# A change to a kernel

A Trainium2 kernel in raw Bass. Each change is traced through the code before it is run; then its result is given, and at the end why.

## The inputs

From the reference program:

~~~python
kernel_name = 'mk_pixart_seq_d2_seqx_r8_73e909'
~~~

The reference program's inputs, by name, type and shape:

~~~text
x: float32 [2, 512, 128]
ctx_1024: float32 [2, 77, 128]
cond_1024: float32 [2, 128]
L0_xcond_ln1_g: float32 [128]
L0_xcond_ln1_b: float32 [128]
L0_xcond_aff1_w: float32 [128, 256]
L0_xcond_aff1_b: float32 [256]
L0_xcond_ln2_g: float32 [128]
L0_xcond_ln2_b: float32 [128]
L0_xcond_aff2_w: float32 [128, 256]
L0_xcond_aff2_b: float32 [256]
L0_xcond_sa_qw: float32 [128, 128]
L0_xcond_sa_qb: float32 [128]
L0_xcond_sa_kw: float32 [128, 128]
L0_xcond_sa_kb: float32 [128]
L0_xcond_sa_vw: float32 [128, 128]
L0_xcond_sa_vb: float32 [128]
L0_xcond_sa_ow: float32 [128, 128]
L0_xcond_sa_ob: float32 [128]
L0_xcond_ca_qw: float32 [128, 128]
L0_xcond_ca_qb: float32 [128]
L0_xcond_ca_kw: float32 [128, 128]
L0_xcond_ca_kb: float32 [128]
L0_xcond_ca_vw: float32 [128, 128]
L0_xcond_ca_vb: float32 [128]
L0_xcond_ca_ow: float32 [128, 128]
L0_xcond_ca_ob: float32 [128]
L0_xcond_ffn_w1: float32 [128, 512]
L0_xcond_ffn_b1: float32 [512]
L0_xcond_ffn_w2: float32 [512, 128]
L0_xcond_ffn_b2: float32 [128]
L1_xcond_ln_gamma: float32 [128]
L1_xcond_ln_beta: float32 [128]
L1_xcond_Wq: float32 [128, 128]
L1_xcond_Wk: float32 [128, 128]
L1_xcond_Wv: float32 [128, 128]
L1_xcond_router_W: float32 [384, 3]
L1_xcond_router_b: float32 [3]
L1_xcond_e_w1: float32 [3, 384, 256]
L1_xcond_e_b1: float32 [3, 256]
L1_xcond_e_w2: float32 [3, 256, 128]
L1_xcond_e_b2: float32 [3, 128]
L1_xcond_gate_w1: float32 [384, 128]
L1_xcond_gate_b1: float32 [128]
L1_xcond_gate_w2: float32 [128, 128]
L1_xcond_gate_b2: float32 [128]
L1_xcond_out_w: float32 [128, 128]
L1_xcond_out_b: float32 [128]
~~~

## The kernel

This version passes the check below. Parts that the changes do not touch are left out, as marked.

~~~python
from contextlib import ExitStack
import concourse.bass as bass
from concourse import mybir
F32 = mybir.dt.float32
BF16 = mybir.dt.bfloat16
ALU = mybir.AluOpType
ACT = mybir.ActivationFunctionType
AX = mybir.AxisListType
B, L, D = 2, 512, 128
H, DH = 16, 8
LC = 77
DFF = 512
P = 128
QT = L // P
E, RH = 3, 256
RC = RH // P
NE = E * RC + 1
NF = DFF // P
EPS = 1e-5
SCALE = 1.0 / (DH ** 0.5)
SCALE1 = D ** -0.5
HEADS = 4
GROUPS = H // HEADS
PARTS = 3
Q_RUNS = [(0, 3), (1, 2), (2, 1)]
K_RUNS = [(None, 3), (None, 2), (None, 1)]
STACK_DMAS = 16 * 3
STRIP_DMAS = 16 * 2
STACK = 6 * DH
STRIP = 64
VECTORS = [("ln1_g", 1), ("ln1_b", 1), ("aff1_b", 2), ("ln2_g", 1), ("ln2_b", 1), ("aff2_b", 2),
           ("sa_qb", 1), ("sa_kb", 1), ("sa_vb", 1), ("sa_ob", 1), ("ca_qb", 1), ("ca_kb", 1),
           ("ca_vb", 1), ("ca_ob", 1), ("ffn_b1", DFF // P), ("ffn_b2", 1), ("ln_gamma", 1),
           ("ln_beta", 1), ("e_b1", E * RC), ("gate_b1", 1), ("gate_b2", 1), ("out_b", 1),
           ("cond", B)]
EARLY = [("vec", sum(n for _, n in VECTORS)), ("aff1_w", 2 * D), ("sa_qw", D), ("sa_kw", D),
         ("sa_vw", D)]
LATE = [("ctxT", B * LC), ("ca_kw", D), ("ca_vw", D), ("Wk", D), ("WqT", D), ("Wv", D),
        ("sa_ow", D), ("ca_qw", D), ("ca_ow", D), ("aff2_w", 2 * D), ("ffn_w1", DFF),
        ("ffn_w2", DFF), ("router_W", 3 * E), ("e_w1", 3 * E * RH), ("e_w2", E * RC * D),
        ("gate_w1", 3 * D), ("gate_w2", D), ("out_w", D)]
def places(fields):
    at, out = 0, {}
    for name, n in fields:
        out[name] = at
        at += n
    return out, at
VEC_AT, _ = places(VECTORS)
EARLY_AT, EARLY_N = places(EARLY)
LATE_AT, LATE_N = places(LATE)
SELF, CROSS = 0, 1
TWO_ONES = 1 + 0x3F80 / 2 ** 23
EVENTS = (4 * QT, 4)
WARM = 8
ROUND = ("M", 0, 1, "M", "V", "M", 2, "M", 3)
WITH_V = ROUND.index("V")
RING = GROUPS
def plan():
    steps = []
    units = [(kind, b, g) for kind in (SELF, CROSS) for b in range(B) for g in range(GROUPS)]
    rounds = [(u, kt) for u in units for kt in range(QT if u[0] == SELF else 1)]
    todo = [(u, e) for u in units for e in range(EVENTS[u[0]])]
    due = {}
    reach = 2 * GROUPS
    def maxima(last_unit):
        if todo and units.index(todo[0][0]) < last_unit:
            u, e = todo.pop(0)
            steps.append(("maxima", u, e))
            if e == EVENTS[u[0]] - 1:
                steps.append(("split",) + u)
    def put(n, place, step):
        due.setdefault((n, place), []).append(step)
    def flush():
        for where in sorted(due):
            steps.extend(step for step in due[where] if step[0] != "reach")
        due.clear()
    for _ in range(EVENTS[SELF]):
        maxima(1)
    steps.append(("mrows",) + units[0])
    for _ in range(WARM):
        maxima(2)
        steps.append(("warm",))
    for n, (unit, kt) in enumerate(rounds):
        kind, b, g = unit
        at = units.index(unit)
        last = kt == (QT if kind == SELF else 1) - 1
        if unit == (CROSS, 1, 0):
            steps.append(("values",) + rounds[n - 1] + (n - 1,))
            flush()
            few = EVENTS[CROSS] // 2
            for step in (("norm", 0, 0), ("norm_back", 0, 0)):
                steps.append(step)
                for _ in range(2 * few):
                    maxima(len(units))
            for k in range(2 * GROUPS - 4):
                for _ in range(few):
                    maxima(len(units))
                if k % 2 == 1:
                    steps.append(("mrows", CROSS, 1, k // 2))
            steps += [("ffn1", 0, c) for c in range(NF)]
            steps += [("mrows", CROSS, 1, k) for k in range((2 * GROUPS - 4) // 2, GROUPS)]
            for c in range(NF):
                put(n + c // 2, WITH_V - 1 + 2 * (c % 2), ("ffn2", 0, c))
            put(n + 2, 0, ("norm", 1, 0))
            put(n + 3, len(ROUND) - 1, ("norm_back", 1, 0))
        if kind == SELF and kt == 2 and units[at + 1][0] == SELF:
            put(n, WITH_V + 1, ("mrows",) + units[at + 1])
        if unit == (SELF, 1, GROUPS - 1):
            put(n, WITH_V + 1, ("mrows", CROSS, 0, kt))
        if last and g % 2 == 1:
            r = g // 2
            put(n + 1, WITH_V + 1, ("gather", kind, b, r))
            put(n + 2, 0, ("natural", kind, b, r))
            put(n + 2, 1, ("normalise", kind, b, r))
            if r == 1:
                put(n + 2, WITH_V + 2, ("turn", kind, b))
                put(n + 3, WITH_V - 1, ("project", kind, b))
                put(n + 3, WITH_V, ("residual", kind, b))
                if kind == SELF:
                    put(n + 3, len(ROUND) - 1, ("queries", b))
                    put(n + 4, 1, ("rests", b))
                    put(n + 5, len(ROUND) - 1, ("reach", (3 + b) * GROUPS))
        for place, token in enumerate(ROUND):
            for step in due.pop((n, place), []):
                if step[0] == "reach":
                    reach = step[1]
                else:
                    steps.append(step)
            if token == "M":
                maxima(reach)
            elif token == "V" and n and unit != (CROSS, 1, 0):
                steps.append(("values",) + rounds[n - 1] + (n - 1,))
            elif token == "V":
                if n == 0:
                    steps.extend([("warm",)] * 2)
            else:
                steps.append(("scores", unit, kt, n, token))
                steps.append(("exps", unit, kt, n, token))
    steps += [("values",) + rounds[-1] + (len(rounds) - 1,), ("gather", CROSS, 1, 1)]
    steps += [("context", 0), ("natural", CROSS, 1, 1), ("hidden_x", 0, 0), ("normalise", CROSS, 1, 1)]
    steps += [("turn", CROSS, 1), ("hidden_x", 0, 1), ("context_probs", 0), ("project", CROSS, 1), ("residual", CROSS, 1)]
    steps += [("context_value", 0), ("norm", 0, 1)]
    steps += [("hidden_ev", 0, 0), ("router", 0), ("hidden_ev", 0, 1)]
    steps += hidden(0, 2, 3)
    steps += [("norm_back", 0, 1), ("router_probs", 0)]
    steps += hidden(0, 3, NE)
    steps += [("ffn1", 1, c) for c in range(NF)] + [("spread", 0)]
    steps += [("ffn2", 1, c) for c in range(NF)] + [("norm", 1, 1)]
    steps += [("combine", 0, c) for c in range(4)] + [("norm_back", 1, 1)]
    steps += [("combine", 0, c) for c in range(4, E * RC)] + [("context", 1), ("routed", 0), ("out", 0)]
    steps += [("hidden_x", 1, 0), ("context_probs", 1), ("hidden_x", 1, 1), ("context_value", 1)]
    steps += [("hidden_ev", 1, 0), ("router", 1), ("hidden_ev", 1, 1)]
    steps += hidden(1, 2, 4) + [("router_probs", 1)] + hidden(1, 4, NE)
    steps += [("spread", 1)] + [("combine", 1, c) for c in range(E * RC)] + [("routed", 1), ("out", 1)]
    return steps
def hidden(b, first, end):
    return [(half, b, c) for c in range(first, end) for half in ("hidden_x", "hidden_ev")]
def counts(steps):
    seen, out = {}, []
    for s in steps:
        k = s[0]
        out.append(seen.get(k, 0))
        seen[k] = out[-1] + 1
    return out
def block_program(nc, x_nat, x_T, early, late, router_b, e_b2, out_T):
    steps = plan()
    nth = counts(steps)
    TURNS = {"mrows": "mT_out", "natural": "o_out", "turn": "oT_out", "project": "x_out",
             "queries": "rest_qx"}
    bank_reader, before = [], None
    for st, n in zip(steps, nth):
        bank_reader.append(before)
        if st[0] in TURNS:
            before = (TURNS[st[0]], n + 1)
    event_at, ev = {}, 0
    for s in steps:
        if s[0] == "maxima":
# ... lines 178 to 181 left out
    ROUNDS = sum(s[0] == "scores" for s in steps) // HEADS
# ... lines 183 to 186 left out
    with ExitStack() as ctx:
        def sb(name, shape, dt=F32):
            return ctx.enter_context(nc.sbuf_tensor(name, shape, dt))
        def psum(name, shape, dt=F32):
            return ctx.enter_context(nc.psum_tensor(name, shape, dt))
        def sem(name):
            return ctx.enter_context(nc.semaphore(name))
# ... lines 194 to 210 left out
        normed = sb("normed", [P, B * QT, D])
        xnT = sb("xnT", [P, B, L])
        QS = sb("QS", [P, B, H // 2, L], BF16)
        KS = sb("KS", [P, B, H // 2, L], BF16)
        QX = sb("QX", [P, B, H // 2, L], BF16)
        KX = sb("KX", [P, H // 2, B * LC], BF16)
# ... lines 217 to 220 left out
        VS = sb("VS", [P, B * QT, H, 32])
        VX = sb("VX", [LC, B, H, 32])
        PT = sb("PT", [P, 2, HEADS, L])
# ... lines 224 to 227 left out
        U = sb("U", [P, 2, L])
        rden = sb("rden", [P, 2, QT, 8])
        O = sb("O", [P, QT, D])
        OT = sb("OT", [P, L])
# ... lines 232 to 234 left out
        v1 = sb("v1", [LC, B, D])
        hbias = sb("hbias", [P, E * RC + 1, B])
        rbias = sb("rbias", [P, B, E])
        hT = VS[:, :, :, :].rearrange("p (b a) h c -> p b (a h c)", b=B).rearrange("p b (f t) -> p b f t", t=L)
# ... lines 239 to 242 left out
        p1T = sb("p1T", [LC, B, L])
        evT = sb("evT", [P, B, L])
        lg = sb("lg", [P, B, QT, E])
        rmx = sb("rmx", [P, B, QT])
        rsum = sb("rsum", [P, B, QT])
        rrec = sb("rrec", [P, B, QT])
        prT = sb("prT", [E, B, L])
        eh = sb("eh", [P, B, E * RC + 1, L])
        rtT = PT[:, 0, 0:2, :]
        gT = PT[:, 0, 2:4, :]
        dT = PT[:, 1, 0:2, :]
        S = psum("S", [P, 3, 512])
        ST = psum("ST", [P, 3, 512])
        UP = psum("UP", [P, 512])
        MB = psum("MB", [P, 512])
        MB16 = MB[:, :].bitcast(BF16)
        def bank(b, i):
            n = 4 * b + i
            if n < 4:
                return ST[:, n, :] if n < 3 else S[:, 2, :]
            return [S[:, 0, :], S[:, 1, :], UP[:, :], MB[:, :]][n - 4]
        def mlp_bank(b, c):
            return S[:, c % 2, :] if b == 0 else bank(b, c)
        def mlp_out_bank(b):
            return S[:, 0, :] if b == 0 else bank(b, 3)
        def norm_bank(site, b, i):
            return S[:, i, :] if (site, b) == (1, 0) else bank(b, i)
        scr_q = nc.dram_tensor("scr_q", [2 * B, 6, P, L], BF16, kind="Internal").ap()
        scr_k = nc.dram_tensor("scr_k", [B, 6, P, L], BF16, kind="Internal").ap()
        scr_kx = nc.dram_tensor("scr_kx", [6, P, B * LC], BF16, kind="Internal").ap()
        def ve(name, i=0, n=1):
            at = EARLY_AT["vec"] + VEC_AT[name] + i
            return w_early[:, at:at + n]
        def we(name, i=0, n=D):
            at = EARLY_AT[name] + i * D
            return w_early[:, at:at + n]
        def wl(name, i=0, n=D):
            at = LATE_AT[name] + i * D
            return w_late[:, at:at + n]
        names = """ld_x ld_early ld_xT ld_late ld_small consts ones_set zeros_set
            aff_ready aff_out stats_out rstd_in rstd_out bn_out normed_out normT_ready xnT_out0 xnT_out1
            q_ready k_ready v_ready q1_out k1_out v_out q2_out k2_out rest_q rest_k q3_out k3_out
            stack_q0 stack_q1 stack_k0 stack_k1 stack_qx0 stack_qx1 stack_kx strips_0 strips_1 strips_qx0 strips_qx1
            ctx_ready ctx_v_ready kx1_out kx_rest kx2_out kx3_out strips_kx vx_out kT1_out v1_out
            mod_step kfold_out small_ready small_out
            s_ready max_out negm_out mp1 mp2 mparts mrows_ready mT_out mrows_in0 mrows_in1
            st_ready exp_out u_ready u_out nat_ready rden_out o_out turn_ready oT_out
            proj_ready x_out qx_ready qx1_out rest_qx qx2_out qx3_out
            n_ready n_stats n_aggr n_var n_rstd n_normed nT_ready nT_out0 nT_out1
            f_ready f_out f2_ready x3_out l_s_ready l_max l_sub l_exp l_sum l_rec l_p l_pT l_pT_out
            l_ev l_ev_out r_ready r_lg r_mx r_sub r_exp r_sum r_rec r_p r_pT r_pT_out
            e_ready e_out pb_ready e_scaled e2_ready rt_out g2_ready g_out d_ready d_out y_out
            stored""".split()
        s = {n: sem(n) for n in names}
        block = ctx.enter_context(nc.Block())
        @block.sync
        def _(sp):
# ... lines 300 to 305 left out
            def stack(scr, dense, runs, done):
                at = 0
                for first, times in runs:
                    if first is None:
                        src = dense[:, 0:times, :]
                    else:
                        src = dense[:, first:first + 1, :].to_broadcast([P, times, dense.shape[2]])
                    sp.dma_start(scr[at:at + times].rearrange("i p t -> p i t"), src).then_inc(done, 16)
                    at += times
            def strips(dst, scr, done):
                for q in range(2):
                    sp.dma_start(dst[STRIP * q:STRIP * q + STACK].rearrange("p k t -> p (k t)"),
                                 scr[:, 64 * q:64 * q + 64, :].rearrange("i (d k) t -> i d (k t)", d=DH)
                                 ).then_inc(done, 16)
            for b in range(B):
# ... lines 321 to 328 left out
                sp.wait_ge(s[f"stack_k{b}"], STACK_DMAS)
                strips(KS[:, b, :, :], scr_k[b], s[f"strips_{b}"])
                if b == 0:
                    sp.wait_ge(s["kx3_out"], 1)
# ... lines 333 to 357 left out
        def _(pool):
# ... lines 359 to 368 left out
            g.affine_select(out=pick[:, :, :], in_=pick[:, :, :], compare_op=ALU.not_equal, fill=1.0,
                            base=0, pattern=[[-1, E], [0, P]], channel_multiplier=1).then_inc(s["consts"], 1)
            for t in (KS[:, :, :, :], KX[:, :, :]):
                g.memset(t.bitcast(F32), TWO_ONES).then_inc(s["ones_set"], 1)
            pool.wait_ge(s["rstd_in"], 1)
# ... lines 374 to 402 left out
        def _(pe):
# ... lines 404 to 410 left out
            for b in range(B):
                for t in range(QT):
                    pe.wait_ge(s["normed_out"], b * QT + t + 1)
                    last = nc.tensor.transpose(ST[:, b, t * P:(t + 1) * P], normed[:, b * QT + t, :], ident[:, :])
                last.then_inc(s["normT_ready"], 1)
            for b in range(B):
                pe.wait_ge(s[f"xnT_out{b}"], 1)
                mm(ST[:, 2 * b, :] if b else S[:, 0, :], we("sa_qw"), xnT[:, b, :], start=True, stop=True).then_inc(s["q_ready"], 1)
                mm(S[:, 1 + b, :], we("sa_kw"), xnT[:, b, :], start=True, stop=True).then_inc(s["k_ready"], 1)
                if b:
                    pe.wait_ge(s["v_out"], 2)
                for t in range(QT):
                    last = mm(UP[:, t * P:(t + 1) * P], xnT[:, b, t * P:(t + 1) * P], we("sa_vw"), start=True, stop=True)
                last.then_inc(s["v_ready"], 1)
            pe.wait_ge(s["ld_late"], 16)
            ctxT = wl("ctxT", 0, B * LC)
            pe.wait_ge(s["aff_out"], 1)
            mm(MB[:, 0:B * LC], wl("ca_kw"), ctxT, start=True, stop=True)
            mm(MB[:, B * LC:2 * B * LC], wl("Wk"), ctxT, start=True, stop=True).then_inc(s["ctx_ready"], 1)
            for b in range(B):
                c = ctxT[:, b * LC:(b + 1) * LC]
                mm(ST[0:LC, 0, b * D:(b + 1) * D], c, wl("ca_vw"), start=True, stop=True)
                last = mm(ST[0:LC, 0, (B + b) * D:(B + b + 1) * D], c, wl("Wv"), start=True, stop=True)
            last.then_inc(s["ctx_v_ready"], 1)
            pe.wait_ge(s["kT1_out"], 1)
            mm(ST[:, 1, 0:B * LC], wl("WqT"), kT1[:, :], start=True, stop=True)
            at = B * LC
            for i in range(2):
                mm(ST[:, 1, at + B * i:at + B * i + B], wl("aff2_w", i), cond, start=True, stop=True)
            at += 2 * B
            mm(ST[:, 1, at:at + 1], wl("sa_ow"), ve("sa_vb"), start=True, stop=True)
            mm(ST[:, 1, at + 1:at + 2], wl("ca_ow"), ve("ca_vb"), start=True, stop=True)
            at += 2
            for c in range(E * RC + 1):
                w = e_w1(wl, c, 2)
                mm(ST[:, 1, at + B * c:at + B * c + B], w, cond, start=True, stop=True)
            at += B * (E * RC + 1)
            pe.wait_ge(s["ld_small"], 32)
            for b in range(B):
                o = ST[:, 1, at + E * b:at + E * b + E]
                mm(o, cond[:, b:b + 1].to_broadcast([P, P]), router_w(w_late, 2), start=True, stop=False)
                last = mm(o, ones_row[:, :], rb_row[:, :], start=False, stop=True)
            last.then_inc(s["small_ready"], 1)
            def maxima(unit, e):
                kind, b, g = unit
                n = event_at[unit, e]
                if n == 0:
                    pe.wait_ge(s["rest_q"], 1)
                    pe.wait_ge(s["rest_k"], 1)
                    pe.wait_ge(s["ones_set"], 8)
                if kind == SELF:
                    pe.wait_ge(s[f"strips_{b}"], 2 * STRIP_DMAS)
                else:
                    pe.wait_ge(s[f"strips_qx{b}"], STRIP_DMAS)
                    pe.wait_ge(s["strips_kx"], STRIP_DMAS)
                if n == 2:
                    pe.wait_ge(s["rest_k"], B)
                if n >= 3:
                    pe.wait_ge(s["max_out"], n - 2)
                p = e % 2
                r = slice(STRIP * p, STRIP * p + STACK)
                if kind == SELF:
                    i, jj = e // 4, e // 2 % 2
                    last = mm(S[:, n % 3, :], QS[r, b, 2 * g + jj, i * P:(i + 1) * P],
                              KS[r, b, 2 * g + jj, :], start=True, stop=True)
                else:
                    for t in range(2):
                        for jj in range(2):
                            q0 = (2 * (e // 2) + t) * P
                            last = mm(S[:, n % 3, (2 * t + jj) * LC:(2 * t + jj + 1) * LC],
                                      QX[r, b, 2 * g + jj, q0:q0 + P], KX[r, 2 * g + jj, b * LC:(b + 1) * LC],
                                      start=True, stop=True)
                last.then_inc(s["s_ready"], 1)
            def scores(unit, kt, n, j):
# ... lines 485 to 496 left out
                if kind == SELF:
                    mm(ST[:, k % 3, :], KS[r, b, block, kt * P:(kt + 1) * P], QS[r, b, block, :],
                       start=True, stop=True).then_inc(s["st_ready"], 1)
                else:
                    mm(ST[0:LC, k % 3, :], KX[r, block, b * LC:(b + 1) * LC], QX[r, b, block, :],
                       start=True, stop=True).then_inc(s["st_ready"], 1)
            def values(unit, kt, n):
                kind, b, g = unit
                nk = QT if kind == SELF else 1
                first = g % 2 == 0 and kt == 0
                final = g % 2 == 1 and kt == nk - 1
                w = (kind * B + b) * 2 + g // 2
                if first:
                    if w:
                        pe.wait_ge(s["u_out"], w)
                    else:
                        pe.wait_ge(s["v_out"], 2 * B)
                    if kind == CROSS:
                        pe.wait_ge(s["vx_out"], 2)
                pe.wait_ge(s["exp_out"], HEADS * (n + 1))
                for j in range(HEADS):
                    h = HEADS * g + j
                    if kind == SELF:
                        last = mm(UP[32 * j:32 * j + 32, :], VS[:, b * QT + kt, h, :], PT[:, n % 2, j, :],
                                  start=first, stop=final)
                    else:
                        last = mm(UP[32 * j:32 * j + 32, :], VX[:, b, h, :], PT[0:LC, n % 2, j, :],
                                  start=first, stop=final)
                last.then_inc(s["u_ready"], 1)
            for i, step in enumerate(steps):
                kind = step[0]
                if kind in TURNS and bank_reader[i]:
                    pe.wait_ge(s[bank_reader[i][0]], bank_reader[i][1])
                elif kind in TURNS:
                    pe.wait_ge(s["kT1_out"], 1)
                    pe.wait_ge(s["kx_rest"], 1)
                if kind == "maxima":
                    maxima(*step[1:])
                elif kind == "warm":
                    if nth[i] == 0:
                        pe.wait_ge(s["v_out"], 2 * B)
                        pe.wait_ge(s[f"strips_0"], 2 * STRIP_DMAS)
                    for _ in range(2):
                        mm(UP[:, :], KS[:, 0, 0, 0:P], KS[:, 0, 0, :], start=True, stop=True)
                elif kind == "scores":
                    scores(*step[1:])
                elif kind == "values":
                    values(*step[1:])
                elif kind == "mrows":
                    n = split_nth[step[1:]]
                    pe.wait_ge(s["mparts"], n + 1)
                    for t in range(QT):
                        last = nc.tensor.transpose(MB16[0:PARTS * HEADS, t * P:(t + 1) * P],
                                                   mpart[:, n % RING, t, :, :, :].rearrange("p q i j -> p (q i j)"), ident16[:, :])
                    last.then_inc(s["mrows_ready"], 1)
                elif kind == "natural":
                    n = nth[i]
                    pe.wait_ge(s["u_out"], n + 1)
                    for t in range(QT):
                        last = nc.tensor.transpose(MB[:, t * P:(t + 1) * P], U[:, n % 2, t * P:(t + 1) * P], ident[:, :])
                    last.then_inc(s["nat_ready"], 1)
                elif kind == "turn":
                    pe.wait_ge(s["o_out"], 2 * nth[i] + 2)
                    for t in range(QT):
                        last = nc.tensor.transpose(MB[:, t * P:(t + 1) * P], O[:, t, :], ident[:, :])
                    last.then_inc(s["turn_ready"], 1)
                elif kind == "project":
                    pe.wait_ge(s["oT_out"], nth[i] + 1)
                    mm(MB[:, :], wl("sa_ow" if step[1] == SELF else "ca_ow"), OT[:, :], start=True, stop=True).then_inc(s["proj_ready"], 1)
                elif kind == "queries":
                    b = step[1]
                    pe.wait_ge(s["x_out"], b + 1)
                    mm(MB[:, :], wl("ca_qw"), xT[:, b, :], start=True, stop=True).then_inc(s["qx_ready"], 1)
                elif kind == "norm":
                    site, b = step[1:]
# ... lines 572 to 588 left out
                elif kind == "ffn1":
                    b, c = step[1:]
                    if c == 0:
                        pe.wait_ge(s[f"nT_out{b}"], 1)
                        if b == 0:
                            pe.wait_ge(s["max_out"], len(event_at))
                    elif b == 0 and c >= 2:
                        pe.wait_ge(s["f_out"], c - 1)
                    mm(mlp_bank(b, c), wl("ffn_w1", c), xnT[:, b, :], start=True, stop=True).then_inc(s["f_ready"], 1)
                elif kind == "ffn2":
                    b, c = step[1:]
                    pe.wait_ge(s["f_out"], NF * (b + 1) if c == 0 else NF * b + c + 1)
                    last = mm(mlp_out_bank(b), wl("ffn_w2", c), hT[:, b, c, :], start=(c == 0), stop=(c == NF - 1))
                    if c == NF - 1:
                        last.then_inc(s["f2_ready"], 1)
                elif kind == "context":
# ... lines 605 to 608 left out
                    for t in range(QT):
                        last = mm(bank(b, 2)[:, t * LC:(t + 1) * LC], xnT[:, b, t * P:(t + 1) * P],
                                  kfold[:, b * LC:(b + 1) * LC], start=True, stop=True)
                    last.then_inc(s["l_s_ready"], 1)
                elif kind == "context_probs":
                    b = step[1]
                    pe.wait_ge(s["l_p"], b + 1)
                    for t in range(QT):
                        last = nc.tensor.transpose(bank(b, 3)[0:LC, t * P:(t + 1) * P], s1[:, b, t, :], ident[:, :])
                    last.then_inc(s["l_pT"], 1)
                elif kind == "context_value":
                    b = step[1]
                    pe.wait_ge(s["l_pT_out"], b + 1)
                    mm(bank(b, 2), v1[:, b, :], p1T[:, b, :], start=True, stop=True).then_inc(s["l_ev"], 1)
                elif kind == "router":
                    b = step[1]
                    pe.wait_ge(s["l_ev_out"], b + 1)
                    for t in range(QT):
                        o = bank(b, 3)[:, t * E:(t + 1) * E]
                        mm(o, xnT[:, b, t * P:(t + 1) * P], router_w(w_late, 0), start=True, stop=False)
                        last = mm(o, evT[:, b, t * P:(t + 1) * P], router_w(w_late, 1), start=False, stop=True)
                    last.then_inc(s["r_ready"], 1)
                elif kind == "hidden_x":
                    b, c = step[1:]
                    if c >= 3:
                        pe.wait_ge(s["e_out"], b * NE + c - 2)
                    mm(bank(b, c % 3), e_w1(wl, c, 0), xnT[:, b, :], start=True, stop=False)
                elif kind == "hidden_ev":
                    b, c = step[1:]
                    pe.wait_ge(s["l_ev_out"], b + 1)
                    mm(bank(b, c % 3), e_w1(wl, c, 1), evT[:, b, :], start=False, stop=True).then_inc(s["e_ready"], 1)
                elif kind == "router_probs":
                    b = step[1]
                    pe.wait_ge(s["r_p"], b + 1)
                    for t in range(QT):
                        last = nc.tensor.transpose(bank(b, 3)[0:E, t * P:(t + 1) * P], lg[:, b, t, :], ident[:, :])
                    last.then_inc(s["r_pT"], 1)
                elif kind == "spread":
                    b = step[1]
                    pe.wait_ge(s["e_out"], (b + 1) * NE)
                    pe.wait_ge(s["r_pT_out"], b + 1)
                    for e in range(E):
                        mm(bank(b, e), pick[:, e, :], prT[:, b, :], start=True, stop=True).then_inc(s["pb_ready"], 1)
                    mm(bank(b, 3), b2_rows[:, :], prT[:, b, :], start=True, stop=False)
                elif kind == "combine":
                    b, c = step[1:]
                    pe.wait_ge(s["e_scaled"], b * E * RC + c + 1)
                    last = mm(bank(b, 3), wl("e_w2", c), eh[:, b, c, :], start=False, stop=(c == E * RC - 1))
                    if c == E * RC - 1:
                        last.then_inc(s["e2_ready"], 1)
                elif kind == "out":
                    b = step[1]
                    mm(bank(b, 0), wl("gate_w2"), eh[:, b, E * RC, :], start=True, stop=True).then_inc(s["g2_ready"], 1)
                    pe.wait_ge(s["rt_out"], b + 1)
                    mm(bank(b, 1), wl("out_w"), rtT[:, b, :], start=True, stop=True).then_inc(s["d_ready"], 1)
        @block.scalar
        def _(act):
            a = nc.scalar.activation
            def first_part(ps, bias, dense, out_sem):
                a(dense, ps, ACT.Identity, bias=bias).then_inc(out_sem, 1)
            act.wait_ge(s["ld_early"], 16)
            act.wait_ge(s["aff_out"], 1)
            act.wait_ge(s["normT_ready"], 2)
            a(xnT[:, 1, :], ST[:, 1, :], ACT.Identity, bias=lnB[:, 0, 1:2], scale=lnA[:, 0, 1:2]).then_inc(s["xnT_out1"], 1)
            def values_out(b):
                act.wait_ge(s["v_ready"], b + 1)
                act.wait_ge(s["ones_set"], 8)
                dst = VS[:, b * QT:(b + 1) * QT, :, :].rearrange("p a (r s j) c -> p (a r) s j c", s=2, j=HEADS)
                src = UP[:, :].rearrange("p (ar s j d) -> p ar s j d", s=2, j=HEADS, d=DH)
                for sl in range(2):
                    nc.scalar.copy(dst[:, :, sl, :, 16 * sl:16 * sl + DH], src[:, :, sl, :, :]).then_inc(s["v_out"], 1)
# ... lines 680 to 689 left out
            dst = VX[:, :, :, :].rearrange("p a (r s j) c -> p (a r) s j c", s=2, j=HEADS)
            src = ST[0:LC, 0, 0:B * D].rearrange("p (ar s j d) -> p ar s j d", s=2, j=HEADS, d=DH)
            for sl in range(2):
                nc.scalar.copy(dst[:, :, sl, :, 16 * sl:16 * sl + DH], src[:, :, sl, :, :]).then_inc(s["vx_out"], 1)
            nc.scalar.copy(v1[:, :, :], ST[0:LC, 0, B * D:2 * B * D].rearrange("p (b d) -> p b d", b=B)).then_inc(s["v1_out"], 1)
            act.wait_ge(s["stack_q0"], STACK_DMAS)
            first_part(ST[:, 2, :], ve("sa_qb"), part[:, 0, 0, :], s["q1_out"])
            act.wait_ge(s["stack_k0"], STACK_DMAS)
            first_part(S[:, 2, :], ve("sa_kb"), part[:, 1, 0, :], s["k1_out"])
            for i, step in enumerate(steps):
                kind = step[0]
                if kind == "exps":
                    unit, kt, n, j = step[1:]
                    rows = P if unit[0] == SELF else LC
                    if n >= 2 and j == 0:
                        act.wait_ge(s["u_ready"], n - 1)
                    k = HEADS * n + j
                    act.wait_ge(s["st_ready"], k + 1)
                    a(PT[0:rows, n % 2, j, :], ST[0:rows, k % 3, :], ACT.Exp, scale=SCALE).then_inc(s["exp_out"], 1)
                elif kind == "mrows":
                    n = nth[i]
# ... lines 711 to 714 left out
                elif kind == "gather":
# ... lines 716 to 720 left out
                    nc.scalar.copy(U[:, n % 2, :], UP[:, :]).then_inc(s["u_out"], 1)
                elif kind == "turn":
                    act.wait_ge(s["turn_ready"], nth[i] + 1)
                    if nth[i]:
# ... lines 725 to 731 left out
                elif kind == "norm_back":
                    site, b = step[1:]
                    act.wait_ge(s["nT_ready"], norm_nth[site, b] + 1)
                    if site == 0:
                        scale, bias = lnA[:, 1, b:b + 1], lnB[:, 1, b:b + 1]
                    else:
                        scale, bias = ve("ln_gamma"), ve("ln_beta")
                    a(xnT[:, b, :], norm_bank(site, b, 1), ACT.Identity, bias=bias, scale=scale).then_inc(s[f"nT_out{b}"], 1)
                elif kind == "ffn1":
                    b, c = step[1:]
                    act.wait_ge(s["f_ready"], b * NF + c + 1)
                    a(hT[:, b, c, :], mlp_bank(b, c), ACT.Gelu, bias=ve("ffn_b1", c)).then_inc(s["f_out"], 1)
                elif kind == "context":
                    b = step[1]
                    act.wait_ge(s["l_sub"], b + 1)
                    a(s1[:, b, :, :], s1[:, b, :, :], ACT.Exp, scale=SCALE1).then_inc(s["l_exp"], 1)
                elif kind == "context_probs":
                    b = step[1]
                    act.wait_ge(s["l_pT"], b + 1)
                    nc.scalar.copy(p1T[:, b, :], bank(b, 3)[0:LC, :]).then_inc(s["l_pT_out"], 1)
                elif kind == "context_value":
                    b = step[1]
                    act.wait_ge(s["l_ev"], b + 1)
                    nc.scalar.copy(evT[:, b, :], bank(b, 2)).then_inc(s["l_ev_out"], 1)
                elif kind == "router":
                    b = step[1]
                    act.wait_ge(s["r_sub"], b + 1)
                    a(lg[:, b, :, :], lg[:, b, :, :], ACT.Exp).then_inc(s["r_exp"], 1)
                elif kind == "hidden_ev":
                    b, c = step[1:]
                    act.wait_ge(s["e_ready"], nth[i] + 1)
                    a(eh[:, b, c, :], bank(b, c % 3), ACT.Silu, bias=hbias[:, c, b:b + 1]).then_inc(s["e_out"], 1)
                elif kind == "out":
                    b = step[1]
                    act.wait_ge(s["g2_ready"], b + 1)
                    a(gT[:, b, :], bank(b, 0), ACT.Sigmoid, bias=ve("gate_b2")).then_inc(s["g_out"], 1)
        @block.vector
        def _(dve):
            v = nc.vector
            dve.wait_ge(s["ld_x"], 16)
            for t in range(B * QT):
                v.bn_stats(stats[:, t, :], xn[:, t, :]).then_inc(s["bn_out"], 1)
            for t in range(B * QT):
                dve.wait_ge(s["bn_out"], t + 1)
                last = v.bn_aggr(mv[:, t, :], stats[:, t, :])
            last.then_inc(s["stats_out"], 1)
            dve.wait_ge(s["stats_out"], 1)
            v.tensor_scalar(rstd[:, :], mv[:, :, 1], EPS, None, ALU.add).then_inc(s["rstd_in"], 1)
            dve.wait_ge(s["aff_ready"], 1)
            modulation(dve, v, s, aff, lnA, lnB, MB[:, 0:2 * B], ve, 0, "aff1_b", "ln1_g", "ln1_b", s["aff_out"])
            dve.wait_ge(s["rstd_out"], 1)
            for t in range(B * QT):
                v.tensor_scalar(normed[:, t, :], xn[:, t, :], mv[:, t, 0:1], rstd[:, t:t + 1],
                                ALU.subtract, ALU.mult).then_inc(s["normed_out"], 1)
            dve.wait_ge(s["normT_ready"], 1)
            dve.wait_ge(s["aff_out"], 1)
            v.tensor_scalar(xnT[:, 0, :], ST[:, 0, :], lnA[:, 0, 0:1], lnB[:, 0, 0:1], ALU.mult, ALU.add).then_inc(s["xnT_out0"], 1)
            def later_parts(ps, bias, dense, rem, n, outs):
                first, r, second, third = [s[x] for x in outs]
                dve.wait_ge(first, n)
                v.scalar_tensor_tensor(rem, ps, bias, dense[:, 0, :], ALU.add, ALU.subtract).then_inc(r, 1)
                dve.wait_ge(r, n)
                v.tensor_copy(dense[:, 1, :], rem).then_inc(second, 1)
                dve.wait_ge(second, n)
                v.tensor_tensor(dense[:, 2, :], rem, dense[:, 1, :], ALU.subtract).then_inc(third, 1)
            Q_OUTS = ("q1_out", "rest_q", "q2_out", "q3_out")
            K_OUTS = ("k1_out", "rest_k", "k2_out", "k3_out")
# ... lines 799 to 802 left out
            dve.wait_ge(s["small_ready"], 1)
            v.tensor_copy(kfold[:, :], ST[:, 1, 0:B * LC]).then_inc(s["kfold_out"], 1)
            at = B * LC
            modulation(dve, v, s, aff, lnA, lnB, ST[:, 1, at:at + 2 * B], ve, 1, "aff2_b", "ln2_g", "ln2_b", s["aff_out"])
            at += 2 * B
            v.tensor_tensor(csa[:, 0:1], ST[:, 1, at:at + 1], ve("sa_ob"), ALU.add)
            v.tensor_tensor(csa[:, 1:2], ST[:, 1, at + 1:at + 2], ve("ca_ob"), ALU.add)
            at += 2
            for b in range(B):
                hp = ST[:, 1, at:at + B * NE].rearrange("p (c b) -> p c b", b=B)
                v.tensor_tensor(hbias[:, 0:NE - 1, b], hp[:, 0:NE - 1, b], ve("e_b1", 0, NE - 1), ALU.add)
                v.tensor_tensor(hbias[:, NE - 1:NE, b], hp[:, NE - 1:NE, b], ve("gate_b1"), ALU.add)
            at += B * NE
            v.tensor_copy(rbias[:, :, :], ST[:, 1, at:at + B * E].rearrange("p (b e) -> p b e", b=B)).then_inc(s["small_out"], 1)
            later_parts(ST[:, 2, :], ve("sa_qb"), part[:, 0, :, :], rest[:, 0, :], 2, Q_OUTS)
            later_parts(S[:, 2, :], ve("sa_kb"), part[:, 1, :, :], rest[:, 1, :], 2, K_OUTS)
            for i, step in enumerate(steps):
# ... lines 820 to 833 left out
                elif kind == "normalise":
# ... lines 835 to 839 left out
                    dve.wait_ge(s["rden_out"], n + 1)
                    if r == 0 and n >= 2:
                        dve.wait_ge(s["turn_ready"], n // 2)
                    for sl in range(2):
# ... lines 844 to 872 left out
                elif kind == "norm_back":
# ... lines 874 to 879 left out
                    last.then_inc(s["n_normed"], 1)
                elif kind == "ffn2" and step[2] == NF - 1:
                    b = step[1]
                    dve.wait_ge(s["f2_ready"], b + 1)
                    v.scalar_tensor_tensor(xT[:, b, :], mlp_out_bank(b), ve("ffn_b2"), xT[:, b, :], ALU.add, ALU.add).then_inc(s["x3_out"], 1)
                elif kind == "context":
                    b = step[1]
                    sc = bank(b, 2)[:, 0:QT * LC].rearrange("p (t k) -> p t k", t=QT)
                    dve.wait_ge(s["l_s_ready"], b + 1)
                    v.tensor_reduce(mx1[:, b, :], sc, AX.X, ALU.max).then_inc(s["l_max"], 1)
                    dve.wait_ge(s["l_max"], b + 1)
                    v.tensor_tensor(s1[:, b, :, :], sc, mx1[:, b, :].unsqueeze(2).to_broadcast([P, QT, LC]), ALU.subtract).then_inc(s["l_sub"], 1)
                elif kind == "context_probs":
                    b = step[1]
                    dve.wait_ge(s["l_exp"], b + 1)
# ... lines 895 to 898 left out
                    v.tensor_tensor(s1[:, b, :, :], s1[:, b, :, :], rec1[:, b, :].unsqueeze(2).to_broadcast([P, QT, LC]), ALU.mult).then_inc(s["l_p"], 1)
                elif kind == "router":
                    b = step[1]
                    dve.wait_ge(s["r_ready"], b + 1)
                    v.tensor_tensor(lg[:, b, :, :], bank(b, 3)[:, 0:QT * E].rearrange("p (t e) -> p t e", t=QT),
                                    rbias[:, b, :].unsqueeze(1).to_broadcast([P, QT, E]), ALU.add).then_inc(s["r_lg"], 1)
                    dve.wait_ge(s["r_lg"], b + 1)
                    v.tensor_reduce(rmx[:, b, :], lg[:, b, :, :], AX.X, ALU.max).then_inc(s["r_mx"], 1)
                    dve.wait_ge(s["r_mx"], b + 1)
                    v.tensor_tensor(lg[:, b, :, :], lg[:, b, :, :], rmx[:, b, :].unsqueeze(2).to_broadcast([P, QT, E]), ALU.subtract).then_inc(s["r_sub"], 1)
                elif kind == "router_probs":
                    b = step[1]
                    dve.wait_ge(s["r_exp"], b + 1)
# ... lines 912 to 916 left out
                    dve.wait_ge(s["r_pT"], b + 1)
                    v.tensor_copy(prT[:, b, :], bank(b, 3)[0:E, :]).then_inc(s["r_pT_out"], 1)
                elif kind == "spread":
                    b = step[1]
                    for e in range(E):
                        dve.wait_ge(s["pb_ready"], b * E + e + 1)
                        for c in range(RC):
                            k = e * RC + c
                            v.tensor_tensor(eh[:, b, k, :], eh[:, b, k, :], bank(b, e), ALU.mult).then_inc(s["e_scaled"], 1)
                elif kind == "routed":
                    b = step[1]
                    dve.wait_ge(s["e2_ready"], b + 1)
                    v.tensor_copy(rtT[:, b, :], bank(b, 3)).then_inc(s["rt_out"], 1)
                elif kind == "out":
                    b = step[1]
                    dve.wait_ge(s["d_ready"], b + 1)
                    dve.wait_ge(s["g_out"], b + 1)
                    v.scalar_tensor_tensor(dT[:, b, :], bank(b, 1), ve("out_b"), gT[:, b, :], ALU.add, ALU.mult).then_inc(s["d_out"], 1)
                    dve.wait_ge(s["d_out"], b + 1)
                    v.tensor_tensor(dT[:, b, :], dT[:, b, :], xT[:, b, :], ALU.add).then_inc(s["y_out"], 1)
def e_w1(wl, c, part):
    if c == E * RC:
        return wl("gate_w1", part)
    return wl("e_w1", (part * E + c // RC) * RC + c % RC)
def router_w(w_late, part):
    at = LATE_AT["router_W"] + part * E
    return w_late[:, at:at + E]
def last_round(steps, gather):
    _, kind, b, r = gather
    return max(s[3] for s in steps if s[0] == "values" and s[1] == (kind, b, 2 * r + 1))
def modulation(dve, v, s, aff, lnA, lnB, ps, ve, site, bias, g, bb, out_sem):
    for i in range(2):
        last = v.tensor_scalar(aff[:, site, i, :], ps[:, B * i:B * i + B], ve(bias, i), None, ALU.add)
    last.then_inc(s["mod_step"], 1)
    dve.wait_ge(s["mod_step"], 2 * site + 1)
    v.tensor_scalar(lnA[:, site, :], aff[:, site, 0, :], ve(g), None, ALU.mult)
    v.tensor_scalar(lnB[:, site, :], aff[:, site, 0, :], ve(bb), None, ALU.mult).then_inc(s["mod_step"], 1)
    dve.wait_ge(s["mod_step"], 2 * site + 2)
    v.tensor_tensor(lnB[:, site, :], lnB[:, site, :], aff[:, site, 1, :], ALU.add).then_inc(out_sem, 1)
def kernel(**inputs):
# ... lines 957 to 967 left out
    def wide(w):
        n = w.shape[0] // P
        return w.reshape(n, P, -1).transpose(1, 0, 2).reshape(P, -1)
# ... lines 971 to 985 left out
    args = [nc.dram_tensor(k, v.shape, mybir.dt.from_np(v.dtype), kind="ExternalInput").ap() for k, v in feeds.items()]
    out = nc.dram_tensor("out_T", (B, D, L), F32, kind="ExternalOutput").ap()
# ... lines 988 to 991 left out
~~~

## The check

Each version is built for the chip and then run in the instruction-level simulator with its race detector on. The run must end, and the outputs must be finite and agree with the reference within bounds. A version can fail by a data race, a semaphore race, a deadlock, NaN or inf, wrong values, a read of memory that it has not written, or a refusal by the build. The simulator fills memory that was never written with NaN and refuses most reads of bytes that still belong to an earlier tile.

## Change 1, to the kernel above

~~~diff
--- before.py
+++ after.py
@@ -55,6 +55,7 @@
 ROUND = ("M", 0, 1, "M", "V", "M", 2, "M", 3)
 WITH_V = ROUND.index("V")
 RING = GROUPS
+HIDDEN_RING = (3, 6)
 def plan():
     steps = []
     units = [(kind, b, g) for kind in (SELF, CROSS) for b in range(B) for g in range(GROUPS)]
@@ -70,10 +71,15 @@
                 steps.append(("split",) + u)
     def put(n, place, step):
         due.setdefault((n, place), []).append(step)
-    def flush():
+    def flush(warms):
         for where in sorted(due):
-            steps.extend(step for step in due[where] if step[0] != "reach")
+            for step in due[where]:
+                if step[0] in ("natural", "turn", "project"):
+                    steps.append(("open", warms))
+                if step[0] != "reach":
+                    steps.append(step)
         due.clear()
+        steps.append(("open", warms))
     for _ in range(EVENTS[SELF]):
         maxima(1)
     steps.append(("mrows",) + units[0])
@@ -86,12 +92,13 @@
         last = kt == (QT if kind == SELF else 1) - 1
         if unit == (CROSS, 1, 0):
             steps.append(("values",) + rounds[n - 1] + (n - 1,))
-            flush()
+            flush(3)
             few = EVENTS[CROSS] // 2
             for step in (("norm", 0, 0), ("norm_back", 0, 0)):
                 steps.append(step)
                 for _ in range(2 * few):
                     maxima(len(units))
+                    steps.append(("open", 3))
             for k in range(2 * GROUPS - 4):
                 for _ in range(few):
                     maxima(len(units))
@@ -148,9 +155,10 @@
     steps += [("ffn2", 1, c) for c in range(NF)] + [("norm", 1, 1)]
     steps += [("combine", 0, c) for c in range(4)] + [("norm_back", 1, 1)]
     steps += [("combine", 0, c) for c in range(4, E * RC)] + [("context", 1), ("routed", 0), ("out", 0)]
-    steps += [("hidden_x", 1, 0), ("context_probs", 1), ("hidden_x", 1, 1), ("context_value", 1)]
-    steps += [("hidden_ev", 1, 0), ("router", 1), ("hidden_ev", 1, 1)]
-    steps += hidden(1, 2, 4) + [("router_probs", 1)] + hidden(1, 4, NE)
+    steps += [("hidden_x", 1, c) for c in range(3)] + [("context_probs", 1)]
+    steps += [("hidden_x", 1, 3), ("context_value", 1), ("hidden_x", 1, 4), ("hidden_x", 1, 5)]
+    steps += [("hidden_ev", 1, 0), ("router", 1)] + [("hidden_ev", 1, c) for c in range(1, 4)]
+    steps += [("router_probs", 1), ("hidden_ev", 1, 4), ("hidden_ev", 1, 5)] + hidden(1, 6, NE)
     steps += [("spread", 1)] + [("combine", 1, c) for c in range(E * RC)] + [("routed", 1), ("out", 1)]
     return steps
 def hidden(b, first, end):
@@ -267,6 +275,10 @@
             return S[:, 0, :] if b == 0 else bank(b, 3)
         def norm_bank(site, b, i):
             return S[:, i, :] if (site, b) == (1, 0) else bank(b, i)
+        def hidden_bank(b, c):
+            if b == 0:
+                return bank(0, c % HIDDEN_RING[0])
+            return [bank(1, 0), bank(1, 1), bank(0, 2), bank(0, 3), bank(0, 0), bank(0, 1)][c % HIDDEN_RING[1]]
         scr_q = nc.dram_tensor("scr_q", [2 * B, 6, P, L], BF16, kind="Internal").ap()
         scr_k = nc.dram_tensor("scr_k", [B, 6, P, L], BF16, kind="Internal").ap()
         scr_kx = nc.dram_tensor("scr_kx", [6, P, B * LC], BF16, kind="Internal").ap()
@@ -532,6 +544,9 @@
                     pe.wait_ge(s["kx_rest"], 1)
                 if kind == "maxima":
                     maxima(*step[1:])
+                elif kind == "open":
+                    for _ in range(step[1]):
+                        mm(ST[:, 0, :], KS[:, 0, 0, 0:P], KS[:, 0, 0, :], start=True, stop=True)
                 elif kind == "warm":
                     if nth[i] == 0:
                         pe.wait_ge(s["v_out"], 2 * B)
@@ -630,13 +645,19 @@
                     last.then_inc(s["r_ready"], 1)
                 elif kind == "hidden_x":
                     b, c = step[1:]
-                    if c >= 3:
-                        pe.wait_ge(s["e_out"], b * NE + c - 2)
-                    mm(bank(b, c % 3), e_w1(wl, c, 0), xnT[:, b, :], start=True, stop=False)
+                    if c >= HIDDEN_RING[b]:
+                        pe.wait_ge(s["e_out"], b * NE + c - HIDDEN_RING[b] + 1)
+                    elif b == 1 and c == 3:
+                        pe.wait_ge(s["rt_out"], 1)
+                    elif b == 1 and c == 4:
+                        pe.wait_ge(s["g_out"], 1)
+                    elif b == 1 and c == 5:
+                        pe.wait_ge(s["d_out"], 1)
+                    mm(hidden_bank(b, c), e_w1(wl, c, 0), xnT[:, b, :], start=True, stop=False)
                 elif kind == "hidden_ev":
                     b, c = step[1:]
                     pe.wait_ge(s["l_ev_out"], b + 1)
-                    mm(bank(b, c % 3), e_w1(wl, c, 1), evT[:, b, :], start=False, stop=True).then_inc(s["e_ready"], 1)
+                    mm(hidden_bank(b, c), e_w1(wl, c, 1), evT[:, b, :], start=False, stop=True).then_inc(s["e_ready"], 1)
                 elif kind == "router_probs":
                     b = step[1]
                     pe.wait_ge(s["r_p"], b + 1)
@@ -760,7 +781,7 @@
                 elif kind == "hidden_ev":
                     b, c = step[1:]
                     act.wait_ge(s["e_ready"], nth[i] + 1)
-                    a(eh[:, b, c, :], bank(b, c % 3), ACT.Silu, bias=hbias[:, c, b:b + 1]).then_inc(s["e_out"], 1)
+                    a(eh[:, b, c, :], hidden_bank(b, c), ACT.Silu, bias=hbias[:, c, b:b + 1]).then_inc(s["e_out"], 1)
                 elif kind == "out":
                     b = step[1]
                     act.wait_ge(s["g2_ready"], b + 1)
~~~

### Trace

1. Hunks in order.
- `HIDDEN_RING = (3, 6)`: a new constant.
- `flush(warms)`: adds `("open", warms)` before each natural, turn and project, and once at its end.
- Unit (CROSS,1,0): calls `flush(3)` and appends `("open", 3)` after each of the 2*few maxima calls that follow both `norm 0 0` and `norm_back 0 0`.
- Tail plan of batch 1: `hidden_x` for c = 1..5 is issued earlier, and `hidden_ev` is regrouped.
- `hidden_bank(b, c)`: ring of 3 for batch 0; for batch 1 the ring S0, S1, ST2, S2, ST0, ST1.
- PE `open`: three matmuls into `ST[:, 0, :]`, reading KS. No wait and no increment.
- PE `hidden_x`/`hidden_ev`: new banks, with waits on e_out, rt_out, g_out and d_out.
- ACT `hidden_ev`: reads `hidden_bank`.

2. Legality of `open`. The operands are `KS[:, 0, 0, 0:P]` and `KS[:, 0, 0, :]`, both bf16, with K=128, M=128 and N=512 into one fp32 bank. The existing `warm` step uses the same operands with UP as its output. The bytes are written by `g.memset(t.bitcast(F32), TWO_ONES)` and by `strips(KS[:, b, :, :], ...)`. The first warm waits on `strips_0` at 2*STRIP_DMAS, and every open follows it on PE. The operands are legal and initialised.

3. Do the opens inside flush overwrite scores that ACT still reads? The SELF units give 8*4 = 32 rounds and (CROSS,0,*) gives 4, so n = 36 at (CROSS,1,0). Round 35 has k = 140..143, in ST slots 2, 0, 1, 2. Just before the flush, PE runs `values` with n-1 = 35, whose wait is `exp_out >= HEADS * (n + 1)` = 144. The last exponentials have completed by then, so ST is idle. The gather, natural, normalise, turn, project and residual steps in the flush work in UP, MB and SBUF. Closed by the exp_out wait.

4. Do `open` steps disturb the bookkeeping? `counts` keys by kind, so the nth of other kinds is unchanged. TURNS has no "open". The printed ACT and DVE branches have no "open" case. No semaphore count moves.

5. The opens after `("norm", 0, 0)`. With few = 4 // 2 = 2, the printed order is: norm 0 0; four times (maxima call, open 3); norm_back 0 0; four times (maxima call, open 3). What does the norm keep in PSUM? `norm_bank(site, b, i)` names S directly only for (1, 0). For (0, 0) it gives `bank(0, i)`, and `bank` returns `ST[:, n, :]` for n < 3. So index 0 is `ST[:, 0, :]` and index 1 is `ST[:, 1, :]`. ACT's norm_back reads index 1 under nT_ready. The bodies of PE norm and DVE norm are left out. What remains printed is an index parameter, the chain `n_ready n_stats n_aggr n_var n_rstd n_normed nT_ready`, and index 1 as the transposed-back result. The other index, holding the rows on which the statistics are taken, is then 0 in all likelihood.

6. Does anything order the first open after DVE's reads of that bank? PE writes index 0 in `norm` and signals n_ready. DVE then takes statistics, aggregates them and ends with `last.then_inc(s["n_normed"], 1)` in its norm_back branch. PE's next instructions are a maxima and then three matmuls into `ST[:, 0, :]`. The `open` branch holds no wait. The maxima's wait is `pe.wait_ge(s["max_out"], n - 2)`. At the first maxima after norm, that count refers to an event at least three back, which stands before norm in the common plan, so it does not cover DVE's norm reads. A wait on n_normed can only belong to norm_back, four opens later. The first open is therefore unordered against DVE's statistics read of ST bank 0.

7. Could program order save it? PE and DVE are separate queues. The Trainium skill's PSUM page says that a TensorE write and a VectorE access to one bank and quadrant at once is a collision, and that the bank must be guarded by a semaphore. Here all four quadrants and all 512 columns overlap, and no semaphore edge from DVE's reads of that bank back to PE covers the first open. If the normalising pass in DVE's norm_back also reads bank 0, the contents are by then KS products, so the values would be wrong too. A detector that looks for missing order meets the unordered pair first.

8. Opens after norm_back. PE's norm_back can only transpose `normed` once n_normed has arrived, so DVE is finished with index 0. ACT reads index 1, which is ST slot 1, a different bank. These twelve matmuls conflict with nothing printed. The fault is confined to the group between norm and norm_back.

9. Batch 1 ring, first trips. c=0 and c=1 use S0 and S1, the banks of the earlier indices. c=2 uses ST2, last read as `bank(0, 2)` by spread 0. PE's combine waits for e_scaled up to 6, after both multiplies of e = 2. c=3 uses S2 = bank(0,3), read by routed 0, and `rt_out >= 1` covers it. c=4 uses ST0, the gate bank of out 0, and `g_out >= 1` covers it. c=5 uses ST1, read by the first DVE step of out 0, and `d_out >= 1` covers it.

10. Last trip. c=6 gives slot 0 and waits e_out >= 7 + 6 - 6 + 1 = 8. Seven increments belong to batch 0, and the eighth is batch 1's c=0, the previous owner of S0. Correct. For batch 0, c=3 waits e_out >= 1, the same number as the old `c - 2`.

11. Does the regrouping deadlock or split a group wrongly? Six groups are open at once, each in its own bank, so no start flag clears another group's bits. `context_value 1` and the context scores use UP, and `context_probs`, `router` and `router_probs` use MB; neither is in the new ring. rt_out, g_out and d_out for batch 0 come from steps placed before `hidden_x 1 3` in the plan and depend only on earlier PE work. `e_ready` is counted through nth, and both engines follow the same order of `hidden_ev`. Spread 1 waits for e_out 14 before it reuses S0 and S1. No cycle and no miscount.

12. Weighing. The hidden ring holds. The `open` matmuls are guarded in the flush and after norm_back, but between norm 0 0 and norm_back 0 0 they write `ST[:, 0, :]`, which is `norm_bank(0, 0, 0)`, while DVE has yet to finish with it. The missing edge is structural on every schedule. The reservation is that the norm bodies are left out, so index 0 is inferred. The forecast is a data race on PSUM bank ST0, with wrong values as its consequence.

Verdict before the run: it fails with a data race (chance of passing: 8 in 100).

### Result

The version failed with a data race.

~~~text
PsumBankConflict: PSUM bank conflict (core 0): DVE READ(ST) and the earlier PE WRITE(ST) both use PSUM bank 3, partitions 0-31, and nothing orders them: the earlier instruction is PE instruction #670 and engine DVE is only synchronized with PE instructions through #649.
Prior Instruction I-1737 :  PE Matmult out=[dt.float32@ST_set:[[1536, 128], [1, 512]]] in=[dt.bfloat16@KS_set:[[8192, 128], [1, 512]], dt.bfloat16@KS_set:[[8192, 128], [1, 128]]] start_tensor_calc=True stop_tensor_calc=True tile_size=(128, 128) tile_position=(0, 0) 
Current Instruction I-3150 : DVE BNStats wait:S[n_ready]>=1 out=[dt.float32@stats_set:[[48, 128], [1, 6]]] in=[dt.float32@ST_set:[[1536, 128], [1, 128]]] 
~~~

## Trying a fix

Step 6 found this: `BNStats` waits for `n_ready` >= 1, covering PE through #649, while the `open` matmul #670 writes ST bank 0, PSUM bank 3. The repair needs a bank outside the norm: `ST[:, 2, :]`, idle since `exp_out` reached 144. A wait for `n_normed` would instead deadlock: DVE's norm_back stands behind maxima that PE issues after the first `open`.

~~~diff
--- before.py
+++ after.py
@@ -547,5 +547,5 @@
                 elif kind == "open":
                     for _ in range(step[1]):
-                        mm(ST[:, 0, :], KS[:, 0, 0, 0:P], KS[:, 0, 0, :], start=True, stop=True)
+                        mm(ST[:, 2, :], KS[:, 0, 0, 0:P], KS[:, 0, 0, :], start=True, stop=True)
                 elif kind == "warm":
                     if nth[i] == 0:
~~~

The norm of batch 0 likely uses only indices 0 and 1 of `norm_bank`, so ST slot 2 has no reader from the end of round 35 until score k = 146, which PE writes after every `open`. No count or allocation changes. The risks are a left-out norm line that uses index 2, and a fault in the batch 1 hidden ring that the race hid; its banks and waits recount correctly. Chance of passing: 90 in 100.

The patched version passed the check.

The run confirms that moving the `open` output to `ST[:, 2, :]` removes the reported conflict and shows no second fault; the patched version was not run on a chip. The patch cures the fault by moving the filler's output off the bank that the norm uses, with no added wait. It keeps every `open` group and the batch 1 ring, and gives up no part of the change. That index 2 is free of the norm was a guess at left-out lines, which the pass supports.

## Why change 1 failed

The rule that decides the case is in the Trainium skill's PSUM page: two engines on one bank and quadrant need an order between them. Before the change, PE ran only maxima into `S` between `norm 0 0` and `norm_back 0 0`, so no wait had to protect ST. On a chip the unordered write could mean a collision, or statistics taken over KS products (not run).

The trace in hindsight. Steps 5 and 6 decided it and hold: index 0 of `norm_bank(0, 0, i)` is `ST[:, 0, :]`, and the `max_out` wait at the first maxima after the norm reaches only events before it. Step 5 inferred from left-out bodies that DVE takes its statistics from index 0; the BNStats read settles that. Step 8 also rested on left-out lines, for the source of the PE transpose. The ring arithmetic of steps 9 to 11 recounts correctly (`e_out` 8 for c = 6, 14 for spread 1), and the patched version, which keeps that ring, passed in the simulator.

To carry over. When filler matmuls are added to keep TensorE busy, list every other engine that may still read or write the output bank, at any address in the same quadrants, at each place they are inserted. Find what orders each such access against the fillers, and check that no data still needed is overwritten.
